# A change to a kernel

A Trainium2 kernel in Tile for eight cores. Each change is traced through the code before it is run; then its result is given, and at the end why.

## The inputs

From the reference program:

~~~python
kernel_name = 'mk_adaln_d1_jaxref_r4_281666'
~~~

The reference program's inputs, by name, type and shape, before any split over the cores:

~~~text
L0_attn_x: bfloat16 [1, 4096, 256]
L0_attn_Wq: bfloat16 [256, 256]
L0_attn_bq: bfloat16 [256]
L0_attn_Wk: bfloat16 [2, 256, 256]
L0_attn_bk: bfloat16 [2, 256]
L0_attn_Wv: bfloat16 [2, 256, 256]
L0_attn_bv: bfloat16 [2, 256]
L0_attn_Wo: bfloat16 [256, 256]
L0_attn_bo: bfloat16 [256]
L0_attn_ln_g: bfloat16 [256]
L0_attn_ln_b: bfloat16 [256]
L0_ffn_gate_w: bfloat16 [256, 8]
L0_ffn_bias: bfloat16 [8]
L0_ffn_up_w: bfloat16 [8, 256, 1024]
L0_ffn_up_b: bfloat16 [8, 1024]
L0_ffn_down_w: bfloat16 [8, 1024, 256]
L0_ffn_down_b: bfloat16 [8, 256]
L0_ffn_sw_up: bfloat16 [256, 1024]
L0_ffn_sb_up: bfloat16 [1024]
L0_ffn_sw_down: bfloat16 [1024, 256]
L0_ffn_sb_down: bfloat16 [256]
L0_c: bfloat16 [1, 256]
L0_wmod: bfloat16 [256, 1536]
~~~

## The kernel

This version passes the check below.

~~~python
import concourse.bass as bass
from concourse import mybir
from concourse.libnrt import PhysicalAddress, get_dma_mask_from_physical, logical_to_physical_core_id
F32 = mybir.dt.float32
BF = mybir.dt.bfloat16
I32 = mybir.dt.int32
U32 = mybir.dt.uint32
ACT = mybir.ActivationFunctionType
ALU = mybir.AluOpType
AX = mybir.AxisListType
ET = mybir.EngineType
GROUPS = [list(range(8))]
def input_shard_spec():
    return {"L0_attn_x": (None, ("core_a", "core_b", "hbm"), None)}
def kernel(tc, ins, outs):
    nc = tc.nc
    with (
        tc.sbuf_pool(name="sb", bufs=1) as sb,
        tc.sbuf_pool(name="wk", bufs=2) as wk,
        tc.psum_pool(name="ps", bufs=2) as ps,
        tc.manual_schedule(engines={ET.PE, ET.Activation, ET.DVE, ET.Pool}),
    ):
        _body(tc, nc, ins, outs[0], sb, wk, ps)
def _body(tc, nc, I, out, sb, wk, ps):
    V, S, G, P = nc.vector, nc.scalar, nc.gpsimd, nc.tensor
    def T(shape, dt, name):
        return sb.tile(shape, dt, name=name)
    def PS(tag, name, dt=F32):
        return ps.tile([128, 512 if dt == F32 else 1024], dt, name=name, tag=tag, bufs=4 if tag == "v" else 2)
    def MM(o, l, r, start=True, stop=True, **k):
        return P.matmul(o, lhsT=l, rhs=r, start=start, stop=stop, **k)
    cc_ = T([128, 2], BF, "ccol")
    nc.scalar.dma_start(out=cc_[:], in_=I["L0_c"].rearrange("o (k p) -> p (o k)", p=128), allow_slow_non_contiguous=True)
    x = T([128, 4, 256], BF, "x")
    nc.sync.dma_start(out=x[:], in_=I["L0_attn_x"][0].rearrange("(p t) c -> p t c", t=4))
    W = T([128, 6, 2, 256], BF, "W")
    nc.sync.dma_start(out=W[:, 0:2], in_=I["L0_attn_Wk"].rearrange("j (k p) c -> p j k c", p=128))
    wmod = T([128, 2, 1536], BF, "wmod")
    wmv = I["L0_wmod"].rearrange("(k p) n -> p k n", p=128)
    nc.sync.dma_start(out=wmod[:, :, 0:768], in_=wmv[:, :, 0:768])
    nc.sync.dma_start(out=W[:, 2:4], in_=I["L0_attn_Wv"].rearrange("j (k p) c -> p j k c", p=128))
    nc.sync.dma_start(out=W[:, 5], in_=I["L0_attn_Wo"].rearrange("(k p) c -> p k c", p=128))
    nc.sync.dma_start(out=W[:, 4], in_=I["L0_attn_Wq"].rearrange("(k p) c -> p k c", p=128))
    nc.sync.dma_start(out=wmod[:, :, 768:1536], in_=wmv[:, :, 768:1536])
    swu = T([128, 2, 1024], BF, "swu")
    nc.sync.dma_start(out=swu[:], in_=I["L0_ffn_sw_up"].rearrange("(k p) n -> p k n", p=128))
    swd = T([128, 8, 256], BF, "swd")
    nc.sync.dma_start(out=swd[:], in_=I["L0_ffn_sw_down"].rearrange("(k p) n -> p k n", p=128))
    gw = T([128, 2, 8], BF, "gw")
    nc.sync.dma_start(out=gw[:], in_=I["L0_ffn_gate_w"].rearrange("(k p) e -> p k e", p=128))
    gbr = T([128, 8], BF, "gbr")
    nc.sync.dma_start(out=gbr[:], in_=I["L0_ffn_bias"].rearrange("(o c) -> o c", o=1).to_broadcast([128, 8]))
    rows = T([72, 128], BF, "rows")
    nc.sync.dma_start(out=rows[0:64, :], in_=I["L0_ffn_up_b"].rearrange("e (a b) -> (e a) b", b=128))
    nc.sync.dma_start(out=rows[64:72, :], in_=I["L0_ffn_sb_up"].rearrange("(a b) -> a b", b=128))
    db = T([9, 256], BF, "db")
    nc.sync.dma_start(out=db[0:8, :], in_=I["L0_ffn_down_b"][:, :])
    nc.sync.dma_start(out=db[8:9, :], in_=I["L0_ffn_sb_down"].rearrange("(o c) -> o c", o=1))
    wuA = T([128, 8, 2, 1024], BF, "wuA")
    wdA = T([128, 8, 8, 256], BF, "wdA")
    E1 = 4
    def load_up(e):
        nc.sync.dma_start(out=wuA[:, e], in_=I["L0_ffn_up_w"][e].rearrange("(k p) n -> p k n", p=128))
    def load_down(e):
        nc.sync.dma_start(out=wdA[:, e], in_=I["L0_ffn_down_w"][e].rearrange("(k p) n -> p k n", p=128))
    vecs = T([128, 6], BF, "vecs")
    nc.sync.dma_start(out=vecs[:, 2:4], in_=I["L0_attn_ln_b"].rearrange("(k p) -> p k", p=128), allow_slow_non_contiguous=True)
    nc.sync.dma_start(out=vecs[:, 4:6], in_=I["L0_attn_bo"].rearrange("(k p) -> p k", p=128), allow_slow_non_contiguous=True)
    for e in range(E1):
        load_up(e)
    ones = T([128, 128], BF, "ones")
    G.memset(ones[:], 1.0)
    bq5 = T([128, 1280], BF, "bq5")
    V.memset(bq5[:, 0:512], 0.0)
    V.memset(bq5[:, 512:1280], 0.0)
    e0 = T([128, 128], BF, "e0")
    G.memset(e0[:], 0.0)
    G.memset(e0[0:1, :], 1.0)
    G.dma_start(out=bq5[0:1, 0:512], in_=I["L0_attn_bk"].rearrange("(o j) c -> o (j c)", o=1))
    id16 = T([128, 128], BF, "id16")
    G.affine_select(out=id16[:], in_=ones[:], pattern=[[-1, 128]], compare_op=ALU.is_equal, fill=0.0, base=0, channel_multiplier=1)
    epsc = T([128, 1], F32, "epsc")
    G.memset(epsc[:], 1e-5)
    half = T([128, 1], F32, "half")
    G.memset(half[:], 0.5)
    mhalf = T([128, 2], F32, "mhalf")
    G.memset(mhalf[:], -0.5)
    G.dma_start(out=bq5[0:1, 512:1024], in_=I["L0_attn_bv"].rearrange("(o j) c -> o (j c)", o=1))
    G.dma_start(out=vecs[:, 0:2], in_=I["L0_attn_ln_g"].rearrange("(k p) -> p k", p=128), allow_slow_non_contiguous=True)
    def warm(n, tag="s"):
        pwarm = PS(tag, "pwarm")
        for _ in range(n):
            MM(pwarm[:].rearrange("p (a b) -> p a b", b=128), ones[:], ones[:].unsqueeze(1).to_broadcast([128, 4, 128]))
    warm(7)
    sc = T([128, 2], BF, "sc")
    S.activation(sc[:], cc_[:], ACT.Silu)
    scf = T([128, 2], F32, "scf")
    st1 = T([128, 4, 6], F32, "st1")
    ag1 = T([128, 4, 2], F32, "ag1")
    ve1 = T([128, 4], F32, "ve1")
    rs1 = T([128, 4], F32, "rs1")
    xn = T([128, 4, 256], BF, "xn")
    for h in (0, 2):
        for t in (h, h + 1):
            V.bn_stats(st1[:, t], x[:, t])
        for t in (h, h + 1):
            V.bn_aggr(ag1[:, t], st1[:, t])
        V.tensor_scalar(ve1[:, h:h + 2], ag1[:, h:h + 2, 1], 1e-5, None, ALU.add)
        G.tensor_tensor(rs1[:, h:h + 2], ve1[:, h:h + 2], mhalf[:], ALU.pow)
    WT = T([128, 2, 4, 256], BF, "WT")
    WqT = T([128, 2, 256], BF, "WqT")
    WoT = T([128, 2, 256], BF, "WoT")
    def wprep(j, src, tag="v"):
        pw = PS(tag, "pw")
        pw3 = pw[:].rearrange("p (a b) -> p a b", b=256)
        for ch in range(2):
            for dh in range(2):
                o = pw3[:, ch, dh * 128:(dh + 1) * 128]
                dg = (ch == dh) and j < 5
                MM(o, src[:, dh, ch * 128:(ch + 1) * 128], id16[:], start=True, stop=not dg)
                if dg:
                    MM(o, id16[:], id16[:], start=False, stop=True)
        return pw3
    pks = [PS("v", "pk") for _ in range(2)]
    for t in range(2):
        MM(pks[t][:], e0[:], bq5[:, 0:512], start=True, stop=False)
    for j in range(2):
        S.copy(WT[:, :, j], wprep(j, W[:, j]))
    mod = T([128, 12], F32, "mod")
    pm = PS("k", "pm")
    def modcols(lo, hi):
        for i in range(lo, hi):
            for k in range(2):
                MM(pm[:, i:i + 1], wmod[:, k, i * 128:(i + 1) * 128], sc[:, k:k + 1], start=(k == 0), stop=(k == 1))
    modcols(0, 6)
    S.copy(mod[:, 0:2], pm[:, 0:2])
    S.activation(mod[:, 2:4], pm[:, 2:4], ACT.Identity, bias=1.0)
    S.copy(mod[:, 4:6], pm[:, 4:6])
    gg = T([128, 2], F32, "gg")
    gsg = T([128, 2], F32, "gsg")
    gmg = T([128, 2], F32, "gmg")
    G.tensor_scalar(gsg[:], mod[:, 4:6], 0.0, 2.0, ALU.is_ge, ALU.mult)
    G.tensor_scalar(gsg[:], gsg[:], 1.0, None, ALU.subtract)
    G.tensor_tensor(gmg[:], mod[:, 4:6], gsg[:], ALU.mult)
    G.tensor_scalar(gmg[:], gmg[:], 0.25, None, ALU.max)
    G.tensor_tensor(gg[:], gmg[:], gsg[:], ALU.mult)
    G.dma_start(out=bq5[0:1, 1024:1280], in_=I["L0_attn_bq"].rearrange("(o c) -> o c", o=1))
    for t in range(4):
        V.tensor_scalar(xn[:, t], x[:, t], ag1[:, t, 0:1], rs1[:, t:t + 1], ALU.subtract, ALU.mult)
    hT = T([128, 2, 512], BF, "hT")
    phs = [PS("s", "ph", BF) for _ in range(2)]
    for h in range(2):
        for k in range(2):
            for t in (2 * h, 2 * h + 1):
                P.transpose(phs[k][:, t * 128:(t + 1) * 128], xn[:, t, k * 128:(k + 1) * 128], id16[:])
        if h == 0:
            for t in (2, 3):
                pk = PS("v", "pk")
                pks.append(pk)
                MM(pk[:], e0[:], bq5[:, 0:512], start=True, stop=False)
        cs = slice(h * 256, (h + 1) * 256)
        S.activation(hT[:, 0, cs], phs[0][:, cs], ACT.Identity, bias=mod[:, 0:1], scale=mod[:, 2:3])
        V.tensor_scalar(hT[:, 1, cs], phs[1][:, cs], mod[:, 3:4], mod[:, 1:2], ALU.mult, ALU.add)
    kk = T([128, 4, 512], BF, "kk")
    vv = T([128, 4, 512], BF, "vv")
    ss = T([128, 4, 32], F32, "ss")
    rss = T([128, 4, 32], F32, "rss")
    nk = T([128, 4, 32], F32, "nk")
    rk = T([128, 4, 32], F32, "rk")
    qr = T([128, 4, 256], BF, "qr")
    q5 = T([128, 4, 256], BF, "q5")
    qs = T([128, 4, 256], BF, "qs")
    qh = T([128, 4, 256], BF, "qh")
    kr = [wk.tile([128, 512], BF, name="kr", tag="kr", bufs=4) for _ in range(4)]
    sq = [wk.tile([128, 512], BF, name="sq", tag="sq", bufs=4) for _ in range(4)]
    def h16(ap):
        return ap.rearrange("p (a b) -> p a b", b=16)
    def qf(tl, h):
        return tl[:, 2 * h:2 * h + 2].rearrange("p a b -> p (a b)")
    def projx(pp, t, rhs, last=True):
        for k in range(2):
            MM(pp, hT[:, k, t * 128:(t + 1) * 128], rhs[k], start=False, stop=(last and k == 1))
    krhs = [WT[:, k, 0:2].rearrange("p a b -> p (a b)") for k in range(2)]
    vrhs = [WT[:, k, 2:4].rearrange("p a b -> p (a b)") for k in range(2)]
    ws5 = T([128, 2, 256], BF, "ws5")
    for t in range(4):
        projx(pks[t][:], t, krhs)
        S.activation(kr[t][:], pks[t][:], ACT.Silu)
    for k in range(2):
        V.tensor_scalar(ws5[:, k], W[:, 5, k], gg[:, k:k + 1], None, ALU.mult)
    lnf = T([128, 2], F32, "lnf")
    V.tensor_copy(lnf[:], vecs[:, 0:2])
    pw3q = wprep(4, W[:, 4], "s")
    S.copy(WqT[:], pw3q)
    pw3v = [wprep(2, W[:, 2], "k"), wprep(3, W[:, 3], "k")]
    S.copy(WT[:, :, 2], pw3v[0])
    S.copy(WT[:, :, 3], pw3v[1])
    pw3o = wprep(5, ws5, "s")
    def kadd(t):
        V.tensor_scalar(kk[:, t], kr[t][:], 0.5, None, ALU.add)
    def ksq(t, e):
        e.tensor_tensor(sq[t][:], kk[:, t], kk[:, t], ALU.mult)
    def kred(t):
        V.tensor_reduce(ss[:, t], h16(sq[t][:]), AX.X, ALU.add)
    kadd(0)
    ksq(0, G)
    kadd(1)
    ksq(1, V)
    kred(1)
    kadd(2)
    mask = T([128, 8, 16], BF, "mask")
    mtmp = T([128, 8, 16], BF, "mtmp")
    G.affine_select(out=mtmp[:], in_=ones[:].rearrange("p (a b) -> p a b", b=16), pattern=[[-16, 8], [0, 16]], compare_op=ALU.is_ge, fill=0.0, base=0, channel_multiplier=1)
    ksq(2, G)
    kadd(3)
    ksq(3, V)
    kred(0)
    kred(3)
    kred(2)
    V.reciprocal(rss[:], ss[:])
    G.affine_select(out=mask[:], in_=mtmp[:], pattern=[[16, 8], [0, 16]], compare_op=ALU.is_ge, fill=0.0, base=15, channel_multiplier=-1)
    pqs = []
    for h in range(2):
        pq = PS("k", "pq") if h == 0 else PS("s", "pq")
        pqs.append(pq)
        for t in range(2):
            o = pq[:, t * 256:(t + 1) * 256]
            for k in range(2):
                MM(o, hT[:, k, (2 * h + t) * 128:(2 * h + t + 1) * 128], WqT[:, k], start=(k == 0), stop=False)
            MM(o, e0[:], bq5[:, 1024:1280], start=False, stop=True)
        S.activation(qf(qr, h), pq[:], ACT.Silu)
    dmy = T([128, 1], F32, "dmy")
    S.activation(dmy[:], epsc[:], ACT.Sqrt)
    S.activation(nk[:], ss[:], ACT.Sqrt)
    pvs = []
    for t in (3, 0, 1, 2):
        pv = PS("v", "pv")
        MM(pv[:], e0[:], bq5[:, 512:1024], start=True, stop=False)
        projx(pv[:], t, vrhs)
        pvs.append(pv)
    pvs = pvs[1:] + pvs[:1]
    pm2 = PS("k", "pm2")
    for i in range(6, 10):
        for k in range(2):
            MM(pm2[:, i:i + 1], wmod[:, k, i * 128:(i + 1) * 128], sc[:, k:k + 1], start=(k == 0), stop=(k == 1))
    pub = PS("k", "pub", BF)
    P.transpose(pub[:, 0:72], rows[:], id16[0:72, 0:72])
    ub = T([128, 72], F32, "ub")
    for h in range(2):
        V.tensor_scalar(qf(q5, h), qf(qr, h), 0.5, None, ALU.add)
    m01 = T([128, 2], F32, "m01")
    V.tensor_reduce(m01[:, 0:1], mask[:, 0:8:2, 0], AX.X, ALU.add)
    V.tensor_reduce(m01[:, 1:2], mask[:, 1:8:2, 0], AX.X, ALU.add)
    V.scalar_tensor_tensor(rk[:], nk[:], 1e-6, rss[:], ALU.subtract, ALU.mult)
    S.copy(vv[:, 3], pvs[3][:])
    S.copy(mod[:, 6:8], pm2[:, 6:8])
    S.activation(mod[:, 8:10], pm2[:, 8:10], ACT.Identity, bias=1.0)
    S.copy(ub[:], pub[:, 0:72])
    kh3 = T([128, 512], BF, "kh3")
    cent = T([128, 2, 256], BF, "cent")
    cbase = T([128, 256], BF, "cbase")
    G.memset(cbase[:], -1.0 / 256.0)
    for k in range(2):
        G.affine_select(out=cent[:, k], in_=cbase[:], pattern=[[-1, 256]], compare_op=ALU.not_equal, fill=255.0 / 256.0, base=128 * k, channel_multiplier=1)
    lnb = T([128, 2, 128], BF, "lnb")
    bog = T([128, 2], F32, "bog")
    dgb = T([128, 2, 128], BF, "dgb")
    G.tensor_tensor(bog[:], vecs[:, 4:6], gg[:], ALU.mult)
    for k in range(2):
        G.tensor_copy(lnb[:, k], vecs[:, 2 + k:3 + k].to_broadcast([128, 128]))
    G.tensor_tensor(h16(kh3[:]), h16(kk[:, 3]), rk[:, 3].unsqueeze(2).to_broadcast([128, 32, 16]), ALU.mult)
    S.copy(WoT[:], pw3o)
    Wg = T([128, 2, 256], BF, "Wg")
    for k in range(2):
        S.mul(Wg[:, k], pw3o[:, k], lnf[:, k:k + 1])
    pst = PS("s", "pst")
    pst3 = pst[:, 0:128].rearrange("p (g d) -> p g d", d=32)
    def vsc(t):
        V.tensor_tensor(h16(vv[:, t]), h16(pvs[t][:]), rk[:, t].unsqueeze(2).to_broadcast([128, 32, 16]), ALU.mult)
    def states(t):
        for g in range(4):
            for q in range(4):
                c = g * 128 + q * 32
                kt = kh3[:, c:c + 32] if t == 3 else kk[:, t, c:c + 32]
                MM(pst3[32 * q:32 * q + 32, g], vv[:, t, c:c + 32], kt, start=(t == 0 and g == 0), stop=(t == 2), skip_group_check=True)
    for t in range(3):
        vsc(t)
    for t in (0, 1, 3, 2):
        states(t)
    S.activation(qf(qs, 0), qf(q5, 0), ACT.Square)
    S.activation(qf(qs, 1), qf(q5, 1), ACT.Square)
    mskd = T([128, 4, 16], F32, "mskd")
    mine = T([128, 4, 16], BF, "mine")
    V.tensor_scalar(mskd[:], pst3[:, :, 0:16], m01[:, 0:1], None, ALU.mult)
    V.scalar_tensor_tensor(mine[:], pst3[:, :, 16:32], m01[:, 1:2], mskd[:], ALU.mult, ALU.add)
    every = T([128, 8, 64], BF, "every")
    full = T([128, 8, 4, 256], BF, "full")
    with tc.collective(replica_groups=GROUPS, shared_outs=[every[:]], sems=1) as cc:
        (recv,) = cc.sems
        cc.remote_dma_broadcast_einops(every[:], mine[:].rearrange("p g d -> p (g d)"), remote_sem=recv, repeat="R p f -> S p R f")
        cc.wait_inc(recv, 16, acquire=[every[:]])
    V.tensor_copy(wuA[0:1, E1:8, 0, 0], mine[0:1, 0, 0:8 - E1])
    V.tensor_copy(wdA[0:1, :, 0, 0], mine[0:1, 0, 0:8])
    for e in range(E1, 8):
        load_up(e)
    for e in range(8):
        load_down(e)
    ssq = T([128, 4, 16], F32, "ssq")
    rsq = T([128, 4, 16], F32, "rsq")
    nq = T([128, 4, 16], F32, "nq")
    rq = T([128, 4, 16], F32, "rq")
    def q16(tl, h):
        return tl[:, 2 * h:2 * h + 2].rearrange("p t (a b) -> p t a b", b=16)
    for h in range(2):
        V.tensor_reduce(ssq[:, 2 * h:2 * h + 2], q16(qs, h), AX.X, ALU.add)
    V.reciprocal(rsq[:], ssq[:])
    WX = T([128, 2, 512], BF, "WX")
    pc = PS("k", "pc")
    pc3 = pc[:].rearrange("p (a b) -> p a b", b=256)
    for m in range(2):
        for k in range(2):
            MM(pc3[:, m], cent[:, k, m * 128:(m + 1) * 128], Wg[:, k], start=(k == 0), stop=(k == 1))
    S.copy(WX[:, :, 0:256], pc3)
    pcg = PS("k", "pcg")
    for k in range(2):
        G.tensor_scalar(dgb[:, k], id16[:], bog[:, k:k + 1], None, ALU.mult)
    for o in range(2):
        for k in range(2):
            MM(pcg[:, o * 128:(o + 1) * 128], lnb[:, k], WoT[:, k, o * 128:(o + 1) * 128], start=(k == 0), stop=False)
        MM(pcg[:, o * 128:(o + 1) * 128], ones[:], dgb[:, o], start=False, stop=True)
    warm(4, "k")
    cga = T([128, 256], F32, "cga")
    S.copy(cga[:], pcg[:, 0:256])
    S.activation(nq[:], ssq[:], ACT.Sqrt)
    V.scalar_tensor_tensor(rq[:], nq[:], 1e-6, rsq[:], ALU.subtract, ALU.mult)
    def qhat(h, e):
        e.tensor_tensor(q16(qh, h), q16(q5, h), rq[:, 2 * h:2 * h + 2].unsqueeze(3).to_broadcast([128, 2, 16, 16]), ALU.mult)
    for k in range(2):
        G.tensor_copy(WX[:, k, 256:512], cent[:, k])
    qhat(0, V)
    qhat(1, G)
    xc = T([128, 4, 256], F32, "xc")
    for t in range(4):
        G.tensor_tensor(xc[:, t], x[:, t], cga[:], ALU.add)
    scb = T([128, 2, 128], BF, "scb")
    iota8 = T([128, 8], F32, "iota8")
    kc = T([128, 9], F32, "kc")
    w9b = T([128, 4, 9], BF, "w9b")
    on8 = T([128, 8], F32, "on8")
    G.iota(iota8[:], pattern=[[1, 8]], base=0, channel_multiplier=0, allow_small_or_imprecise_dtypes=True)
    G.iota(kc[:], pattern=[[1, 9]], base=1, channel_multiplier=0, allow_small_or_imprecise_dtypes=True)
    G.memset(w9b[:], 1.0)
    G.memset(on8[:], 1.0)
    for k in range(2):
        G.tensor_copy(scb[:, k], sc[:, k:k + 1].to_broadcast([128, 128]))
    pss = PS("s", "pss")
    for r in range(8):
        MM(pss[:, 0:64], id16[:], every[:, r], start=(r == 0), stop=(r == 7))
    s0 = T([128, 32], F32, "s0")
    sp = T([128, 2, 16], F32, "sp")
    V.tensor_scalar(s0[:], pss[:, 0:32], 1.0 / (4096.0 * 4096.0), None, ALU.mult)
    V.tensor_tensor(sp[:].rearrange("p a b -> p (a b)"), s0[:], pss[:, 32:64], ALU.mult)
    ST = T([128, 2, 8, 16], BF, "ST")
    for a in range(2):
        V.tensor_tensor(ST[:, a], mask[:], sp[:, a].unsqueeze(1).to_broadcast([128, 8, 16]), ALU.mult)
    qT = T([128, 4, 2, 128], BF, "qT")
    for h in range(2):
        pqt = PS("k", "pqt", BF)
        for t in range(2):
            for a in range(2):
                P.transpose(pqt[:, (2 * t + a) * 128:(2 * t + a + 1) * 128], qh[:, 2 * h + t, a * 128:(a + 1) * 128], id16[:])
        (S.copy if h == 0 else V.tensor_copy)(qT[:, 2 * h:2 * h + 2].rearrange("p t a b -> p (t a b)"), pqt[:, 0:512])
    MS = T([128, 2, 512], BF, "MS")
    for a in range(2):
        pms = PS("s", "pms")
        MM(pms[:], ST[:, a].rearrange("p a b -> p (a b)"), WX[:, a])
        for lo in (256, 0):
            (S.copy if a == 0 else V.tensor_copy)(MS[:, a, lo:lo + 256], pms[:, lo:lo + 256])
    x1 = T([128, 4, 256], F32, "x1")
    va = T([128, 4, 2], F32, "va")
    stv = T([128, 6], F32, "stv")
    sdA = T([128, 4], F32, "sdA")
    rsA = T([128, 4], F32, "rsA")
    st2 = T([128, 4, 6], F32, "st2")
    ag2 = T([128, 4, 2], F32, "ag2")
    sdB = T([128, 4], F32, "sdB")
    rsB = T([128, 4], F32, "rsB")
    nbB = T([128, 4], F32, "nbB")
    xn2 = T([128, 4, 256], BF, "xn2")
    h2T = T([128, 2, 512], BF, "h2T")
    junk = T([128, 256], BF, "junk")
    pys = []
    for t in range(4):
        py = PS("v", "py")
        for lo in (256, 0):
            for a in range(2):
                MM(py[:, lo:lo + 256], qT[:, t, a], MS[:, a, lo:lo + 256], start=(a == 0), stop=(a == 1))
        pys.append(py)
        if t == 1:
            V.bn_stats(stv[:], py[:, 256:512])
            V.bn_aggr(va[:, t], stv[:])
        else:
            S.activation(junk[:], py[:, 256:512], ACT.Square, scale=0.0625, accum_out=va[:, t, 1:2])
        if t % 2 == 1:
            S.activation(sdA[:, t - 1:t + 1], va[:, t - 1:t + 1, 1], ACT.Sqrt, bias=epsc[:])
    def x1stat(t):
        V.scalar_tensor_tensor(x1[:, t], pys[t][:, 0:256], rsA[:, t:t + 1], xc[:, t], ALU.mult, ALU.add)
    def h2tr(h, ph):
        for k in range(2):
            for t in range(2):
                P.transpose(ph[k][:, t * 128:(t + 1) * 128], xn2[:, 2 * h + t, k * 128:(k + 1) * 128], id16[:])
    def h2ev(h, k, ph, e):
        o, i = h2T[:, k, h * 256:(h + 1) * 256], ph[k][:, 0:256]
        if e is S:
            S.activation(o, i, ACT.Identity, bias=mod[:, 6 + k:7 + k], scale=mod[:, 8 + k:9 + k])
        else:
            V.tensor_scalar(o, i, mod[:, 8 + k:9 + k], mod[:, 6 + k:7 + k], ALU.mult, ALU.add)
    warm(6, "s")
    V.reciprocal(rsA[:, 0:2], sdA[:, 0:2])
    x1stat(0)
    x1stat(1)
    V.bn_stats(st2[:, 0], x1[:, 0])
    V.bn_stats(st2[:, 1], x1[:, 1])
    V.bn_aggr(ag2[:, 0], st2[:, 0])
    V.reciprocal(rsA[:, 2:4], sdA[:, 2:4])
    V.bn_aggr(ag2[:, 1], st2[:, 1])
    x1stat(2)
    S.activation(sdB[:, 0:2], ag2[:, 0:2, 1], ACT.Sqrt, bias=epsc[:])
    V.reciprocal(rsB[:, 0:2], sdB[:, 0:2])
    x1stat(3)
    V.scalar_tensor_tensor(nbB[:, 0:2], ag2[:, 0:2, 0], -1.0, rsB[:, 0:2], ALU.mult, ALU.mult)
    V.bn_stats(st2[:, 2], x1[:, 2])
    for t in range(2):
        S.activation(xn2[:, t], x1[:, t], ACT.Identity, bias=nbB[:, t:t + 1], scale=rsB[:, t:t + 1])
    V.bn_stats(st2[:, 3], x1[:, 3])
    for t in (2, 3):
        V.bn_aggr(ag2[:, t], st2[:, t])
    S.activation(sdB[:, 2:4], ag2[:, 2:4, 1], ACT.Sqrt, bias=epsc[:])
    pwx = PS("k", "pwx")
    for t in range(2):
        for _ in range(2):
            MM(pwx[:].rearrange("p (a b) -> p a b", b=256), ones[:], xn2[:, t].unsqueeze(1).to_broadcast([128, 2, 256]))
    ph0 = [PS("s", "ph2", BF), PS("s", "ph2", BF)]
    h2tr(0, ph0)
    h2ev(0, 0, ph0, S)
    V.reciprocal(rsB[:, 2:4], sdB[:, 2:4])
    for t in (2, 3):
        V.tensor_scalar(xn2[:, t], x1[:, t], ag2[:, t, 0:1], rsB[:, t:t + 1], ALU.subtract, ALU.mult)
    h2ev(0, 1, ph0, V)
    ph1 = [PS("k", "ph2", BF), PS("k", "ph2", BF)]
    h2tr(1, ph1)
    h2ev(1, 0, ph1, S)
    S.activation(dmy[:], epsc[:], ACT.Gelu)
    h2ev(1, 1, ph1, V)
    pz = PS("s", "pz")
    for t in range(4):
        for k in range(2):
            MM(pz[:, t * 8:t * 8 + 8], h2T[:, k, t * 128:(t + 1) * 128], gw[:, k], start=(k == 0), stop=(k == 1))
    zz = T([128, 4, 8], F32, "zz")
    V.tensor_tensor(zz[:], pz[:, 0:32].rearrange("p (a b) -> p a b", b=8), gbr[:].unsqueeze(1).to_broadcast([128, 4, 8]), ALU.add)
    th = T([128, 4, 8], F32, "th")
    S.activation(th[:], zz[:], ACT.Tanh, scale=0.5)
    sg = T([128, 4, 8], F32, "sg")
    V.tensor_scalar(sg[:], th[:], 0.5, 0.5, ALU.mult, ALU.add)
    m8 = T([128, 4, 8], F32, "m8")
    i8 = T([128, 4, 8], U32, "i8")
    for t in range(4):
        V.max(m8[:, t], sg[:, t])
    for t in range(4):
        V.max_index(i8[:, t], m8[:, t], sg[:, t])
    fi = T([128, 4, 2], F32, "fi")
    V.tensor_copy(fi[:], i8[:, :, 0:2])
    oh = T([128, 2, 4, 8], F32, "oh")
    for s in range(2):
        V.tensor_tensor(oh[:, s], iota8[:].unsqueeze(1).to_broadcast([128, 4, 8]), fi[:, :, s:s + 1].to_broadcast([128, 4, 8]), ALU.is_equal)
    msk = T([128, 4, 8], BF, "msk")
    V.tensor_tensor(msk[:], oh[:, 0], oh[:, 1], ALU.add)
    pcnt = PS("s", "pcnt")
    pgb = PS("k", "pgb")
    ha = T([128, 8, 512], BF, "ha")
    def up(w, m, bias):
        pu = PS("v", "pu")
        for k in range(2):
            MM(pu[:], w(k, m), h2T[:, k], start=(k == 0), stop=(k == 1))
        S.activation(ha[:, m], pu[:], ACT.Gelu, bias=bias[:, m:m + 1])
    def swup(k, m):
        return swu[:, k, m * 128:(m + 1) * 128]
    def swdn(m):
        return swd[:, m]
    def down(D, w, m, last=True):
        for t in range(4):
            MM(D[t // 2][:, (t % 2) * 256:(t % 2) * 256 + 256], ha[:, m, t * 128:(t + 1) * 128], w(m), start=(m == 0 and t % 2 == 0), stop=(m == 7 and last), skip_group_check=True)
    for m in range(6):
        up(swup, m, ub[:, 64:72])
    for k in range(2):
        MM(pgb[:, 0:256], scb[:, k], wmod[:, k, 1280:1536], start=(k == 0), stop=(k == 1))
    for t in range(4):
        MM(pcnt[:, 0:8], ones[:], msk[:, t], start=(t == 0), stop=(t == 3))
    av = T([128, 8], F32, "av")
    V.tensor_scalar(av[:], pcnt[:, 0:8], 0.0, None, ALU.is_gt)
    cum = T([128, 8], F32, "cum")
    V.tensor_tensor_scan(cum[:], on8[:], av[:], 0.0, ALU.mult, ALU.add)
    tv = T([128, 8], F32, "tv")
    V.tensor_tensor(tv[:], av[:], cum[:], ALU.mult)
    V.tensor_copy(kc[:, 8:9], cum[:, 7:8])
    eq = T([128, 9, 8], F32, "eq")
    V.tensor_tensor(eq[:], tv[:].unsqueeze(1).to_broadcast([128, 9, 8]), kc[:].unsqueeze(2).to_broadcast([128, 9, 8]), ALU.is_equal)
    li = T([128, 9, 8], F32, "li")
    V.tensor_tensor(li[:], eq[:], iota8[:].unsqueeze(1).to_broadcast([128, 9, 8]), ALU.mult)
    meta = T([128, 10], I32, "meta")
    lf = T([128, 9], F32, "lf")
    V.tensor_reduce(lf[:], li[:], AX.X, ALU.add)
    V.tensor_copy(meta[:, 0:9], lf[:])
    V.tensor_copy(meta[:, 9:10], cum[:, 7:8])
    den = T([128, 4, 1], F32, "den")
    V.tensor_tensor(den[:], m8[:, :, 0:1], m8[:, :, 1:2], ALU.add)
    V.tensor_scalar(den[:], den[:], 1e-6, None, ALU.add)
    V.reciprocal(den[:], den[:])
    ws = T([128, 4, 8], F32, "ws")
    V.tensor_tensor(ws[:], sg[:], den[:].to_broadcast([128, 4, 8]), ALU.mult)
    w8 = T([128, 4, 8], F32, "w8")
    V.tensor_tensor(w8[:], ws[:], msk[:], ALU.mult)
    V.tensor_copy(w9b[:, :, 0:8], w8[:])
    ubt = T([128, 8, 8, 8], F32, "ubt")
    V.tensor_tensor(ubt[:], eq[:, 0:8].unsqueeze(2).to_broadcast([128, 8, 8, 8]), ub[:, 0:64].rearrange("p (e m) -> p m e", m=8).unsqueeze(1).to_broadcast([128, 8, 8, 8]), ALU.mult)
    ubs = T([128, 8, 8], F32, "ubs")
    V.tensor_reduce(ubs[:], ubt[:], AX.X, ALU.add)
    wst = T([128, 4, 9, 8], F32, "wst")
    V.tensor_tensor(wst[:], eq[:].unsqueeze(1).to_broadcast([128, 4, 9, 8]), w8[:].unsqueeze(2).to_broadcast([128, 4, 9, 8]), ALU.mult)
    wsel = T([128, 4, 9], F32, "wsel")
    V.tensor_reduce(wsel[:], wst[:], AX.X, ALU.add)
    why = "the list holds expert indices 0..7"
    def pick(k):
        r = nc.values_load(meta[0:1, k:k + 1], engines=[ET.PE], min_val=0, max_val=7, skip_runtime_bounds_check_because=why)
        def u(kk_, m):
            return wuA[:, bass.ds(r, 1), kk_, m * 128:(m + 1) * 128].rearrange("p o c -> p (o c)")
        def d(m):
            return wdA[:, bass.ds(r, 1), m].rearrange("p o c -> p (o c)")
        return u, d
    DS = [PS("k", "DS0"), PS("s", "DS1")]
    for m in range(4):
        down(DS, swdn, m, last=False)
    for m in range(6, 8):
        up(swup, m, ub[:, 64:72])
        down(DS, swdn, m - 2, last=False)
    down(DS, swdn, 6, last=False)
    pw9 = PS("s", "pw9", BF)
    for t in range(4):
        P.transpose(pw9[0:9, t * 128:(t + 1) * 128], w9b[:, t], id16[:])
    w9T = T([9, 512], BF, "w9T")
    V.tensor_copy(w9T[:], pw9[0:9, 0:512])
    down(DS, swdn, 7, last=False)
    for t in range(4):
        MM(DS[t // 2][:, (t % 2) * 256:(t % 2) * 256 + 256], w9T[:, t * 128:(t + 1) * 128], db[:], start=False, stop=True, skip_group_check=True)
    acc = T([128, 4, 256], F32, "acc")
    for h in range(2):
        V.tensor_copy(acc[:, 2 * h:2 * h + 2].rearrange("p a b -> p (a b)"), DS[h][:])
    gb = T([128, 256], F32, "gb")
    gsgn = T([128, 256], F32, "gsgn")
    gmag = T([128, 256], F32, "gmag")
    V.tensor_scalar(gsgn[:], pgb[:, 0:256], 0.0, 2.0, ALU.is_ge, ALU.mult)
    V.tensor_scalar(gsgn[:], gsgn[:], 1.0, None, ALU.subtract)
    V.tensor_tensor(gmag[:], pgb[:, 0:256], gsgn[:], ALU.mult)
    V.scalar_tensor_tensor(gb[:], gmag[:], 0.25, gsgn[:], ALU.max, ALU.mult)
    nact = nc.values_load(meta[0:1, 9:10], min_val=2, max_val=8, skip_runtime_bounds_check_because="two to eight experts are in use")
    u0, d0 = pick(0)
    for m in range(8):
        up(u0, m, ubs[:, 0])
    def step(k, dprev):
        u, d = pick(k)
        D = [PS("k", "D0"), PS("s", "D1")]
        for m in range(8):
            down(D, dprev, m)
            up(u, m, ubs[:, k])
        for t in range(4):
            V.scalar_tensor_tensor(acc[:, t], D[t // 2][:, (t % 2) * 256:(t % 2) * 256 + 256], wsel[:, t, k - 1:k], acc[:, t], ALU.mult, ALU.add)
        return d
    def nest(k, dprev):
        with tc.If(nact > k):
            d = step(k, dprev)
            if k < 7:
                nest(k + 1, d)
    _, dlast = pick(8)
    nest(2, step(1, d0))
    res = full[:, 0]
    ov = out[0].rearrange("(r p t) c -> p r t c", r=8, t=4)
    pds = [None] * 4
    mx = T([128, 4], F32, "mx")
    ag = T([128, 4, 256], F32, "ag")
    def fin_acc(t):
        pd = PS("v", "pd")
        for m in range(8):
            MM(pd[:, 0:256], ha[:, m, t * 128:(t + 1) * 128], dlast(m), start=(m == 0), stop=(m == 7))
        V.scalar_tensor_tensor(acc[:, t], pd[:, 0:256], wsel[:, t, 8:9], acc[:, t], ALU.mult, ALU.add)
        G.tensor_tensor(ag[:, t], acc[:, t], gb[:], ALU.mult)
    def fin_max(t):
        V.tensor_reduce(mx[:, t:t + 1], acc[:, t], AX.X, ALU.max, apply_absolute_value=True)
    def fin_eps(t):
        V.tensor_scalar(mx[:, t:t + 1], mx[:, t:t + 1], 1e-5, None, ALU.add)
    def route(arm):
        rank = arm.logical % 8
        dst = logical_to_physical_core_id(arm.logical - rank, arm.node_id_4)
        return rank, PhysicalAddress.from_phys(dst, node_id=arm.node_id_4), get_dma_mask_from_physical(arm.pa.phys, dst)
    def arrivals(arm):
        me, n = arm.pa.phys, 0
        for r in range(1, 8):
            src = logical_to_physical_core_id(arm.logical + r, arm.node_id_4)
            n += bin(get_dma_mask_from_physical(src, me)).count("1")
        return n
    with tc.collective(replica_groups=GROUPS, shared_outs=[full[:]], sems=8) as cc:
        def send(t):
            for arm in tc.SwitchCoreId([ET.Pool, ET.SP], n=256):
                if arm.logical % 8 == 0:
                    if t == 0:
                        cc.wait_entry_barrier(synchronizes=[full[:]])
                    nc.sync.dma_start(out=ov[:, 0:1, t], in_=full[:, 0:1, t])
                    cc.wait_inc(cc.sems[t], arrivals(arm), acquire=[full[:, 1:8, t]])
                    if t > 0:
                        nc.sync.dma_start(out=ov[:, 1:8, t - 1], in_=full[:, 1:8, t - 1])
                    if t == 3:
                        nc.sync.dma_start(out=ov[:, 1:8, t], in_=full[:, 1:8, t])
                else:
                    rank, pa, mask = route(arm)
                    cc.remote_dma(full[:, rank, t], res[:, t], remote_sem=cc.sems[t], local_sem=cc.sems[4 + t], pid=pa.pnc, routing_id=pa.rid, dma_engine_mask=mask)
                    if t == 3:
                        for u in range(4):
                            cc.wait_inc(cc.sems[4 + u], bin(mask).count("1"), acquire_for_writing=[res[:, u]], block_collective=True)
        def fin_res(t):
            V.reciprocal(mx[:, t:t + 1], mx[:, t:t + 1])
            V.scalar_tensor_tensor(res[:, t], ag[:, t], mx[:, t:t + 1], x1[:, t], ALU.mult, ALU.add)
            send(t)
        fin_acc(0)
        fin_max(0)
        for t in range(1, 4):
            fin_acc(t)
            fin_eps(t - 1)
            fin_max(t)
            fin_res(t - 1)
        fin_eps(3)
        fin_res(3)
~~~

## The check

Each version is built for the chip and then run in the instruction-level simulator with its race detector on. The run must end, and the outputs must be finite and agree with the reference within bounds. A version can fail by a data race, a semaphore race, a deadlock, NaN or inf, wrong values, a read of memory that it has not written, or a refusal by the build. The simulator fills memory that was never written with NaN and refuses most reads of bytes that still belong to an earlier tile. Tile gives a tile its slot at its first write; tiles of one tag take their slots in the order in which the code first writes them, while other ready work may be reordered; a deadlock over slots is found when the kernel is built. The race detector takes semaphore waits and drains, with what follows from them, as order. Queue order serves between TensorE's matmuls and transposes, except in the row-tile case below; on another engine it does not order a compute instruction's write after an earlier compute instruction's read, whatever the distance. It also counts as data races, when nothing orders them, two engines on one PSUM bank and 32-partition quadrant, reads included; two matmuls from different row tiles of one tiling mode into one bank and quadrant; and two Pool instructions in which different Q7 cores both read or both write the same 16 partitions, the cores being counted from each operand's start partition. A wait on an engine's compute instruction covers its earlier compute instructions. Most reads of SBUF or PSUM bytes last written under another tensor's name are refused, padding included.

## Change 1, to the kernel above

~~~diff
--- before.py
+++ after.py
@@ -42,6 +42,9 @@
     nc.sync.dma_start(out=W[:, 5], in_=I["L0_attn_Wo"].rearrange("(k p) c -> p k c", p=128))
     nc.sync.dma_start(out=W[:, 4], in_=I["L0_attn_Wq"].rearrange("(k p) c -> p k c", p=128))
     nc.sync.dma_start(out=wmod[:, :, 768:1536], in_=wmv[:, :, 768:1536])
+    vecs = T([128, 6], BF, "vecs")
+    nc.sync.dma_start(out=vecs[:, 2:4], in_=I["L0_attn_ln_b"].rearrange("(k p) -> p k", p=128), allow_slow_non_contiguous=True)
+    nc.sync.dma_start(out=vecs[:, 4:6], in_=I["L0_attn_bo"].rearrange("(k p) -> p k", p=128), allow_slow_non_contiguous=True)
     swu = T([128, 2, 1024], BF, "swu")
     nc.sync.dma_start(out=swu[:], in_=I["L0_ffn_sw_up"].rearrange("(k p) n -> p k n", p=128))
     swd = T([128, 8, 256], BF, "swd")
@@ -58,14 +61,11 @@
     nc.sync.dma_start(out=db[8:9, :], in_=I["L0_ffn_sb_down"].rearrange("(o c) -> o c", o=1))
     wuA = T([128, 8, 2, 1024], BF, "wuA")
     wdA = T([128, 8, 8, 256], BF, "wdA")
-    E1 = 4
+    E1 = 3
     def load_up(e):
         nc.sync.dma_start(out=wuA[:, e], in_=I["L0_ffn_up_w"][e].rearrange("(k p) n -> p k n", p=128))
     def load_down(e):
         nc.sync.dma_start(out=wdA[:, e], in_=I["L0_ffn_down_w"][e].rearrange("(k p) n -> p k n", p=128))
-    vecs = T([128, 6], BF, "vecs")
-    nc.sync.dma_start(out=vecs[:, 2:4], in_=I["L0_attn_ln_b"].rearrange("(k p) -> p k", p=128), allow_slow_non_contiguous=True)
-    nc.sync.dma_start(out=vecs[:, 4:6], in_=I["L0_attn_bo"].rearrange("(k p) -> p k", p=128), allow_slow_non_contiguous=True)
     for e in range(E1):
         load_up(e)
     ones = T([128, 128], BF, "ones")
@@ -477,21 +477,27 @@
     V.tensor_tensor(msk[:], oh[:, 0], oh[:, 1], ALU.add)
     pcnt = PS("s", "pcnt")
     pgb = PS("k", "pgb")
+    PU = [PS("v", "pu0"), PS("v", "pu1")]
     ha = T([128, 8, 512], BF, "ha")
-    def up(w, m, bias):
-        pu = PS("v", "pu")
+    hs_ = [kk[:, m] for m in range(4)] + [vv[:, m] for m in range(4)]
+    ha_ = [ha[:, m] for m in range(8)]
+    ND = 3
+    def up(w, m, bias, dst=None):
+        pu = PU[m % 2]
         for k in range(2):
             MM(pu[:], w(k, m), h2T[:, k], start=(k == 0), stop=(k == 1))
-        S.activation(ha[:, m], pu[:], ACT.Gelu, bias=bias[:, m:m + 1])
+        S.activation((dst or ha_)[m], pu[:], ACT.Gelu, bias=bias[:, m:m + 1])
     def swup(k, m):
         return swu[:, k, m * 128:(m + 1) * 128]
     def swdn(m):
         return swd[:, m]
-    def down(D, w, m, last=True):
+    def down1(D, w, m, t, src=None, stop=False):
+        MM(D[t // 2][:, (t % 2) * 256:(t % 2) * 256 + 256], (src or ha_)[m][:, t * 128:(t + 1) * 128], w(m), start=(m == 0 and t % 2 == 0), stop=stop, skip_group_check=True)
+    def down(D, w, m, src=None, last=True):
         for t in range(4):
-            MM(D[t // 2][:, (t % 2) * 256:(t % 2) * 256 + 256], ha[:, m, t * 128:(t + 1) * 128], w(m), start=(m == 0 and t % 2 == 0), stop=(m == 7 and last), skip_group_check=True)
+            down1(D, w, m, t, src, stop=(m == 7 and last))
     for m in range(6):
-        up(swup, m, ub[:, 64:72])
+        up(swup, m, ub[:, 64:72], hs_)
     for k in range(2):
         MM(pgb[:, 0:256], scb[:, k], wmod[:, k, 1280:1536], start=(k == 0), stop=(k == 1))
     for t in range(4):
@@ -538,23 +544,18 @@
             return wdA[:, bass.ds(r, 1), m].rearrange("p o c -> p (o c)")
         return u, d
     DS = [PS("k", "DS0"), PS("s", "DS1")]
-    for m in range(4):
-        down(DS, swdn, m, last=False)
-    for m in range(6, 8):
-        up(swup, m, ub[:, 64:72])
-        down(DS, swdn, m - 2, last=False)
-    down(DS, swdn, 6, last=False)
+    up(swup, 6, ub[:, 64:72], hs_)
+    down(DS, swdn, 0, hs_, last=False)
+    up(swup, 7, ub[:, 64:72], hs_)
+    for m in range(1, ND):
+        down(DS, swdn, m, hs_, last=False)
     pw9 = PS("s", "pw9", BF)
     for t in range(4):
         P.transpose(pw9[0:9, t * 128:(t + 1) * 128], w9b[:, t], id16[:])
     w9T = T([9, 512], BF, "w9T")
     V.tensor_copy(w9T[:], pw9[0:9, 0:512])
-    down(DS, swdn, 7, last=False)
-    for t in range(4):
-        MM(DS[t // 2][:, (t % 2) * 256:(t % 2) * 256 + 256], w9T[:, t * 128:(t + 1) * 128], db[:], start=False, stop=True, skip_group_check=True)
     acc = T([128, 4, 256], F32, "acc")
-    for h in range(2):
-        V.tensor_copy(acc[:, 2 * h:2 * h + 2].rearrange("p a b -> p (a b)"), DS[h][:])
+    accb = qs
     gb = T([128, 256], F32, "gb")
     gsgn = T([128, 256], F32, "gsgn")
     gmag = T([128, 256], F32, "gmag")
@@ -566,14 +567,22 @@
     u0, d0 = pick(0)
     for m in range(8):
         up(u0, m, ubs[:, 0])
+        if m == 3:
+            for t in range(4):
+                MM(DS[t // 2][:, (t % 2) * 256:(t % 2) * 256 + 256], w9T[:, t * 128:(t + 1) * 128], db[:], start=False, stop=False, skip_group_check=True)
+    DD = [[PS('v', 'D0'), PS('v', 'D1')], [PS('k', 'D2'), PS('s', 'D3')]]
     def step(k, dprev):
         u, d = pick(k)
-        D = [PS("k", "D0"), PS("s", "D1")]
+        D = DD[k % 2]
         for m in range(8):
             down(D, dprev, m)
             up(u, m, ubs[:, k])
         for t in range(4):
-            V.scalar_tensor_tensor(acc[:, t], D[t // 2][:, (t % 2) * 256:(t % 2) * 256 + 256], wsel[:, t, k - 1:k], acc[:, t], ALU.mult, ALU.add)
+            pd = D[t // 2][:, (t % 2) * 256:(t % 2) * 256 + 256]
+            if k == 1:
+                V.tensor_scalar(acc[:, t], pd, wsel[:, t, 0:1], None, ALU.mult)
+            else:
+                V.scalar_tensor_tensor(acc[:, t], pd, wsel[:, t, k - 1:k], acc[:, t], ALU.mult, ALU.add)
         return d
     def nest(k, dprev):
         with tc.If(nact > k):
@@ -587,14 +596,29 @@
     pds = [None] * 4
     mx = T([128, 4], F32, "mx")
     ag = T([128, 4, 256], F32, "ag")
-    def fin_acc(t):
-        pd = PS("v", "pd")
+    af = acc
+    ORDER = (0, 2, 1, 3)
+    shc = xc
+    for t in ORDER[0:2]:
+        S.copy(accb[:, t], acc[:, t])
+    def fin_shared(t):
+        for m in range(ND, 8):
+            down1(DS, swdn, m, t, hs_)
+    def fin_acc(i):
+        t = ORDER[i]
+        pd = PU[i % 2]
+        sh = DS[t // 2][:, (t % 2) * 256:(t % 2) * 256 + 256]
         for m in range(8):
             MM(pd[:, 0:256], ha[:, m, t * 128:(t + 1) * 128], dlast(m), start=(m == 0), stop=(m == 7))
-        V.scalar_tensor_tensor(acc[:, t], pd[:, 0:256], wsel[:, t, 8:9], acc[:, t], ALU.mult, ALU.add)
-        G.tensor_tensor(ag[:, t], acc[:, t], gb[:], ALU.mult)
+            if m == 3:
+                MM(sh, id16[:], accb[:, t], start=False, stop=True, skip_group_check=True)
+                S.copy(shc[:, t], sh)
+                if i < 2:
+                    S.copy(accb[:, ORDER[i + 2]], acc[:, ORDER[i + 2]])
+        V.scalar_tensor_tensor(af[:, t], pd[:, 0:256], wsel[:, t, 8:9], shc[:, t], ALU.mult, ALU.add)
+        G.tensor_tensor(ag[:, t], af[:, t], gb[:], ALU.mult)
     def fin_max(t):
-        V.tensor_reduce(mx[:, t:t + 1], acc[:, t], AX.X, ALU.max, apply_absolute_value=True)
+        V.tensor_reduce(mx[:, t:t + 1], af[:, t], AX.X, ALU.max, apply_absolute_value=True)
     def fin_eps(t):
         V.tensor_scalar(mx[:, t:t + 1], mx[:, t:t + 1], 1e-5, None, ALU.add)
     def route(arm):
@@ -608,33 +632,37 @@
             n += bin(get_dma_mask_from_physical(src, me)).count("1")
         return n
     with tc.collective(replica_groups=GROUPS, shared_outs=[full[:]], sems=8) as cc:
-        def send(t):
+        def send(i):
+            t = ORDER[i]
             for arm in tc.SwitchCoreId([ET.Pool, ET.SP], n=256):
                 if arm.logical % 8 == 0:
-                    if t == 0:
+                    if i == 0:
                         cc.wait_entry_barrier(synchronizes=[full[:]])
                     nc.sync.dma_start(out=ov[:, 0:1, t], in_=full[:, 0:1, t])
                     cc.wait_inc(cc.sems[t], arrivals(arm), acquire=[full[:, 1:8, t]])
-                    if t > 0:
-                        nc.sync.dma_start(out=ov[:, 1:8, t - 1], in_=full[:, 1:8, t - 1])
-                    if t == 3:
-                        nc.sync.dma_start(out=ov[:, 1:8, t], in_=full[:, 1:8, t])
+                    for u in ([ORDER[i - 1]] if i else []) + ([t] if i == 3 else []):
+                        nc.sync.dma_start(out=ov[:, 1:8, u], in_=full[:, 1:8, u])
                 else:
                     rank, pa, mask = route(arm)
                     cc.remote_dma(full[:, rank, t], res[:, t], remote_sem=cc.sems[t], local_sem=cc.sems[4 + t], pid=pa.pnc, routing_id=pa.rid, dma_engine_mask=mask)
-                    if t == 3:
+                    if i == 3:
                         for u in range(4):
                             cc.wait_inc(cc.sems[4 + u], bin(mask).count("1"), acquire_for_writing=[res[:, u]], block_collective=True)
-        def fin_res(t):
+        def fin_res(i):
+            t = ORDER[i]
             V.reciprocal(mx[:, t:t + 1], mx[:, t:t + 1])
             V.scalar_tensor_tensor(res[:, t], ag[:, t], mx[:, t:t + 1], x1[:, t], ALU.mult, ALU.add)
-            send(t)
+            send(i)
+        fin_shared(ORDER[0])
+        fin_shared(ORDER[1])
         fin_acc(0)
-        fin_max(0)
-        for t in range(1, 4):
-            fin_acc(t)
-            fin_eps(t - 1)
-            fin_max(t)
-            fin_res(t - 1)
-        fin_eps(3)
+        fin_max(ORDER[0])
+        for i in range(1, 4):
+            if i > 1:
+                fin_shared(ORDER[i])
+            fin_acc(i)
+            fin_eps(ORDER[i - 1])
+            fin_max(ORDER[i])
+            fin_res(i - 1)
+        fin_eps(ORDER[3])
         fin_res(3)
~~~

### Trace

1. Hunks in order.
   - `vecs` and its two sync DMAs move before `swu`.
   - `E1` goes from 4 to 3, which alters the early `load_up` loop, the gating copy into `wuA` and the late loop.
   - `PU` holds two long-lived "v" tiles. `hs_` views `kk` and `vv`, `ND = 3`, and `up`, `down` and the new `down1` take a destination or source list.
   - The shared down-projection is cut to m = 0..2 before the experts. The `DS` to `acc` copies go, and `accb = qs`.
   - The `db` matmuls move inside the first expert's loop at m == 3.
   - `DD` names four accumulators: "v", "v", "k", "s". Step 1 starts `acc` by a multiply.
   - The tail adds `ORDER`, `shc = xc`, `fin_shared`, an identity matmul of `accb` into `DS`, and sends in `ORDER`.

2. `vecs` and `E1`. Columns 2:6 come from sync and 0:2 from `G.dma_start(out=vecs[:, 0:2]`, still after the tile call. Readers (`lnf`, `bog`, `lnb`) come later. With E1 = 3, `wuA[0:1, E1:8, 0, 0]` is 5 elements and `mine[0:1, 0, 0:8 - E1]` is 5. Early loads are e = 0,1,2 and late loads 3..7, so all eight slabs are written.

3. PSUM slots, tag "v" (4 banks). The last earlier users are the four `py` tiles, read by `x1stat` and the variance ops. Then come `pu0`, `pu1` (shared up m = 0,1), `D0`, `D1` (step 1). That is four tiles, each taking a retired `py` bank. The old `pu` and `pd` requests are gone; `fin_acc` uses `PU[i % 2]`. Nothing asks for a fifth "v" slot.

4. Tag "k" (2 banks). After the `ph2` pair, `pgb` is first written after six shared ups and `DS0` at `down(DS, swdn, 0, ...)`. `D2` is first written in step 2. `DS0` now lives to the end, so `D2` must take the bank of `pgb`. The last readers of `pgb` are the `gsgn` and `gmag` lines on VectorE, written before `pick(0)` and depending on nothing later. No cycle.

5. Tag "s" (2 banks). First writes run `pz`, `pcnt`, `DS1`, `pw9`, `D3`. `DS1` takes the bank of `pz` once `zz` has read it, and `pw9` that of `pcnt` after `av`. `D3` takes the bank of `pw9` after `V.tensor_copy(w9T[:], pw9[0:9, 0:512])`. `DS1` stays. Does anything later wait for `D2` or `D3` to be released? Nothing more is first written in "k" or "s", so it does not matter that their accessors sit in nested `If` blocks.

6. Could an untaken `If` leave `D2` or `D3` read but never written? With nact = 2, `nest(2)` is skipped whole, and `D2`/`D3` are named only inside `step`. Step 3 uses `D0`/`D1`, written outside the `If`; steps 4 and 6 reuse `D2`/`D3` inside step 2's block. Each step restarts with `start=(m == 0 and t % 2 == 0)`. At t = 0 this clears the bank's bits, so t = 1 at m = 0 finds clear bits and overwrites, as the Trainium skill's PSUM page states for disjoint columns. The restart of `D0` in step 3 follows VectorE reads from step 1 on the same tile, a recorded dependency.

7. `up` with only two banks. Trip m = 0 uses `pu0`, m = 1 `pu1`, m = 2 `pu0` again, after the Gelu of m = 0 has read it; m = 7 waits for m = 5. In a step, TensorE's `down(D, dprev, m)` precedes `up(u, m)`, so ScalarE overwrites `ha[:, m]` after the matmuls that read it. The waits point backward in program order.

8. `hs_` aliases: `kk[:, m]` and `vv[:, m]` are bf16 [128, 512], the shape of `ha[:, m]`. Their old readers are `kh3`, `ksq` and `states`, all before the exchange. They are the same tile objects, so the bytes keep one name and Tile tracks the overwrites. Shared up m = 0..7 fills all eight slices: six first, then `up(swup, 6` and `up(swup, 7`. The expert loops write `ha`, not these, so m = 3..7 still hold shared activations when `fin_shared` reads them.

9. Arithmetic of `DS`. Before the experts: m = 0,1,2. At m == 3 of expert 0: `w9T` times `db`. At the tail: m = `range(3, 8)`, five terms, then `id16` times `accb`. Only m == 0 with even t carries start; m = 3..7 and the rest carry False. No matmul in another bank clears these bits. Every column pair therefore sums shared output, biases and `accb` once. The bank stays bound to `DS` across all the `If` blocks because its last access is in `fin_acc`.

10. `acc`. `step(1)` is outside any `If` and writes all four slices with `V.tensor_scalar(acc[:, t], pd, wsel[:, t, 0:1], None, ALU.mult)`, one PSUM input and a per-partition scalar, legal on VectorE. Later steps add weight k − 1. The last expert is `pick(8)` with weight `wsel[:, t, 8:9]`, as `kc[:, 8:9]` holds the count. For nact = 2: step 1 gives expert 0, the tail gives expert 1. Complete, with no double count.

11. `accb` trips. Before the tail, slices 0 and 2 are copied. `fin_acc(0)` uses slice 0 and copies `ORDER[2]` = 1; `fin_acc(1)` uses slice 2 and copies 3; then 1 and 3 are used. `af = acc`: is a slice overwritten before its copy? `af[:, 0]` at i = 0, `af[:, 2]` at i = 1, `af[:, 1]` at i = 2, after its copy at i = 0. The order holds. `qs` was last read by the `ssq` reductions. `id16` and `accb` are both bf16, and the output is tokens by 256 in fp32, matching the ScalarE copy into `shc`.

12. Does rounding `acc` to bf16 break the bounds? It costs about 2^-9 relative on a partial sum whose operands are already bf16, before a division by the row maximum. Small beside existing roundings; the bounds are not printed.

13. Bank sharing in the tail. ScalarE reads `DS0` columns of t = 0 at i = 0. The next writes to `DS0` are `fin_shared(1)` at i = 2; t = 2 lives in `DS1`. The pair is the same tensor and bank, which Tile's bank tracker serializes even for disjoint columns. Likewise `fin_shared(3)` against the read of t = 2. `PU[0]` at i = 2 follows VectorE's read at i = 0. All the matmuls use 128 rows, so no row tiles arise.

14. `shc = xc`: Pool wrote `xc`, VectorE read it in `x1stat`, ScalarE now overwrites. It is the same tile, so the wait is generated. `shc` and `wsel` are in SBUF and `pd` is the only PSUM input of the final multiply-add.

15. Sends. `ORDER` is 0,2,1,3. Senders increment `cc.sems[t]`; core 0 waits on the same index with `arrivals(arm)`. Core 0 stores for i = 1: u = 0; i = 2: u = 2; i = 3: u = 1 and 3. Each slice goes out once after its wait. The entry barrier is at i = 0, and the four local waits are at i = 3, after all four remote DMAs. `fin_eps` and `fin_max` index by token tile, `fin_res` by i; each `mx` column gets max, eps, reciprocal in turn. The last pair is `fin_eps(ORDER[3])`, `fin_res(3)`.

16. Weighing. No fault was found. The riskiest access is the long-lived `DS` group, read by ScalarE per column half while TensorE still has the other half to accumulate; Tile's same-bank dependency and the single `start` at m == 0 close it. Some doubt remains over tiles made outside an `If` and first written inside it, and over the bf16 step. The forecast is a pass.

Verdict before the run: it passes the check (chance of passing: 84 in 100).

### Result

The version passed the check.

## Why change 1 passed

A near version deadlocked:

~~~text
concourse.bass_interp.DeadlockException: Deadlock detected!
Tile D0_1030 (needed by I-952, BassTileConditionalBlock from kernel.py::586) is waiting for a slot of tag 'k' of pool 'ps' (bufs=2); only 1 of that tag's slots is held (by DS0_793), but this control-flow block can't start until as many are free as its body uses.
If the tiles on a line above must be live at the same time, raise bufs= for their tag or give some of them another tag.
Core 0, ins I-1398, InstTensorCopy from kernel.py::601 deadlocked waiting for instruction I-1096, InstTensorScalarPtr from kernel.py::583 to complete in instruction I-1398
[cut]
~~~

From that version to this one:

~~~diff
--- before.py
+++ after.py
@@ -478,4 +478,5 @@
     pcnt = PS("s", "pcnt")
     pgb = PS("k", "pgb")
+    PU = [PS("v", "pu0"), PS("v", "pu1")]
     ha = T([128, 8, 512], BF, "ha")
     hs_ = [kk[:, m] for m in range(4)] + [vv[:, m] for m in range(4)]
@@ -483,5 +484,5 @@
     ND = 3
     def up(w, m, bias, dst=None):
-        pu = PS("v", "pu")
+        pu = PU[m % 2]
         for k in range(2):
             MM(pu[:], w(k, m), h2T[:, k], start=(k == 0), stop=(k == 1))
@@ -570,7 +571,8 @@
             for t in range(4):
                 MM(DS[t // 2][:, (t % 2) * 256:(t % 2) * 256 + 256], w9T[:, t * 128:(t + 1) * 128], db[:], start=False, stop=False, skip_group_check=True)
+    DD = [[PS('v', 'D0'), PS('v', 'D1')], [PS('k', 'D2'), PS('s', 'D3')]]
     def step(k, dprev):
         u, d = pick(k)
-        D = [PS("k", "D0"), PS("s", "D1")] if k % 2 else [PS("v", "D0"), PS("v", "D1")]
+        D = DD[k % 2]
         for m in range(8):
             down(D, dprev, m)
@@ -605,5 +607,5 @@
     def fin_acc(i):
         t = ORDER[i]
-        pd = PS("v", "pd")
+        pd = PU[i % 2]
         sh = DS[t // 2][:, (t % 2) * 256:(t % 2) * 256 + 256]
         for m in range(8):
~~~

The easy place to break was PSUM slots around the nested `If` blocks, since `DS` now stays live until `fin_acc`, after them. As the message puts it, that version's control-flow block can't start until as many slots of the tag are free as its body uses; a tile that already holds its slot, as `D2` does here, asks for no new one.

In the near version `step` made new tiles on each call, "k"/"s" for odd k. Steps 3, 5 and 7 lie inside the outermost `If`, so its body asked for "k" again while `DS0_793` held one of the two slots. The message names only that holder, so one slot was free and the block still could not start: the body needed both.

Here `DD = [[PS('v', 'D0'), PS('v', 'D1')], [PS('k', 'D2'), PS('s', 'D3')]]` is made once. `D = DD[k % 2]` picks `D2`/`D3` for step 1, so both are first written outside any `If`, after `pgb` and `pw9` retire. Steps 3, 5 and 7 reuse them and ask for no new "k" or "s" slot.

Only `D0`/`D1` are first written inside a block, in step 2. `PU` keeps `pu0` and `pu1` for every `up` and for `fin_acc`, so "v" holds two plus two of its four slots. Per-call `pu` tiles would have raised the body's demand.

On a chip. No chip run of this version is shown, and a pass in the simulator leaves that open.

The trace in hindsight. The forecast was right, but the slot argument pairs accumulators with the wrong steps. `DD[k % 2]` at k = 1 is `DD[1]`.

Step 3, "`D0`, `D1` (step 1)": they belong to step 2.

Step 4, "`D2` is first written in step 2": it is step 1.

Step 6, "Step 3 uses `D0`/`D1`, written outside the `If`; steps 4 and 6 reuse `D2`/`D3`": step 1 writes `D2`/`D3` outside, steps 3, 5 and 7 reuse them, and steps 2, 4 and 6 use `D0`/`D1`. So it is `D0`/`D1` that an untaken `If` leaves unwritten, and nothing outside the `If` reads them. The restart in its last sentence is that of `D2`.

Step 5's no-more-requests point holds and decides. Step 13's "All the matmuls use 128 rows" holds for the tail only: the `db` matmuls into `DS`, issued earlier, contract over 9 rows. Step 16 ranked `DS` reads above block slots. The pass settles, in the simulator, its doubts on first writes inside an `If` and bf16 rounding.

To carry over. When a change keeps a PSUM tile live across nested `If` blocks, evaluate the tile-list index for each step and count, per tag, the slots first taken inside the block against those still held outside.
